# A change to a kernel

A Trainium2 kernel in raw Bass for eight cores. Each change is traced through the code before it is run; then its result is given, and at the end why.

## The inputs

From the reference program:

~~~python
kernel_name = 'mk_conv_seq_d2_conv_nchw64_r2_8c1685'
~~~

The reference program's inputs, by name, type and shape, before any split over the cores:

~~~text
x: float32 [32, 32, 32, 32]
L0_conv_pe_g: float32 [32]
L0_conv_pe_b: float32 [32]
L0_conv_norm1_g: float32 [2, 32]
L0_conv_norm1_b: float32 [2, 32]
L0_conv_qkv_w: float32 [2, 32, 96]
L0_conv_qkv_b: float32 [2, 96]
L0_conv_proj_w: float32 [2, 32, 32]
L0_conv_proj_b: float32 [2, 32]
L0_conv_rpb: float32 [2, 225, 8]
L0_conv_norm2_g: float32 [2, 32]
L0_conv_norm2_b: float32 [2, 32]
L0_conv_fc1_w: float32 [2, 32, 64]
L0_conv_fc1_b: float32 [2, 64]
L0_conv_fc2_w: float32 [2, 64, 32]
L0_conv_fc2_b: float32 [2, 32]
L1_conv_Wg: float32 [16, 32]
L1_conv_bg: float32 [16]
L1_conv_Wz: float32 [32, 16]
L1_conv_bz: float32 [32]
~~~

## The kernel

This version passes the check below. Parts that the changes do not touch are left out, as marked.

~~~python
from contextlib import ExitStack
import numpy as np
import concourse.bass as bass
from concourse import mybir
F32 = mybir.dt.float32
F32R = mybir.dt.float32r
ACT = mybir.ActivationFunctionType
ALU = mybir.AluOpType
AX_X = mybir.AxisListType.X
P = 128
CORES = 8
C, SIDE = 32, 32
QUAD = P // C
IMGS = QUAD
TOK = SIDE * SIDE
WS, SHIFT, NH = 8, 4, 8
HD = C // NH
WTOK = WS * WS
# ... lines 19 to 22 left out
HALF = 512
HALVES = TOK // HALF
UNITS0 = (SIDE // WS) * (SIDE // (2 * WS))
GCOL = 32
EXP_AND_LN, GELU = 6, 10
def shape_constants():
# ... lines 29 to 46 left out
    ind = np.zeros((P, 4, 2, WTOK), f)
# ... lines 48 to 63 left out
    cls = np.zeros((P, 2, WTOK), f)
    off = np.zeros((P, 3, WTOK), f)
# ... lines 66 to 81 left out
    at, spans = 0, {}
# ... lines 83 to 89 left out
def lay_out(w):
# ... lines 91 to 95 left out
        for name, key, at in (("n1g", "norm1_g", 0), ("n1b", "norm1_b", 0), ("n2g", "norm2_g", 0), ("n2b", "norm2_b", 0),
                              ("qb", "qkv_b", 0), ("kb", "qkv_b", C), ("vb", "qkv_b", 2 * C), ("pb", "proj_b", 0),
                              ("f2b", "fc2_b", 0), ("f1b0_", "fc1_b", 0), ("f1b1_", "fc1_b", C)):
# ... lines 99 to 113 left out
    table = w["rpb"].transpose(0, 2, 1)
# ... lines 115 to 118 left out
def build(nc, x, consts, spans, weights, places, biases, out):
    ctx = ExitStack()
    with ctx:
        def sb(name, shape, dt=F32, where=ctx):
            return where.enter_context(nc.sbuf_tensor(name, shape, dt))
        def sem(name):
            return ctx.enter_context(nc.semaphore(name))
        ps = ctx.enter_context(nc.psum_tensor("ps", [P, 8, HALF], F32))
        xa = sb("xa", [P, TOK])
        xb = sb("xb", [P, TOK])
        cst = sb("cst", [P, consts.shape[1]])
        def const(name):
            return cst[:, spans[name][0]:spans[name][1]]
        ident, centre = const("ident"), const("centre")
# ... lines 133 to 135 left out
        def v(name):
            return wts[:, places[name][0]:places[name][1]]
# ... lines 138 to 148 left out
        folds = sb("folds", [P, 2, 6])
        def fold(blk, c):
            return folds[:, blk, c:c + 1]
# ... lines 152 to 171 left out
        sq = sb("sq", [P, HALVES, HALF])
        lnv = sb("lnv", [P, HALVES, HALF])
# ... lines 174 to 179 left out
        cls = sb("cls", [P, P], F32R)
        off = sb("off", [P, 3, WTOK], F32R)
        ind = sb("ind", [P, 4, P], F32R)
        vx = sb("vx", [P, 2, 4, NH, 32])
        hn = sb("hn", [P, TOK])
        hs = sb("hs", [P, 3, P])
        q32 = sb("q32", [P, 2, 2, WTOK])
# ... lines 187 to 192 stand in the diff
        lden = sb("lden", [P, 4 * WTOK])
        rden = sb("rden", [P, 2, 4, WTOK])
        ots = sb("ots", [P, 2, 4, WTOK])
        s_const = sem("s_const")
        s_x = [sem(f"s_x{h}") for h in range(HALVES)]
        s_wts, s_rest, s_bm, s_biask = (
            sem("s_wts"), sem("s_rest"), sem("s_bm"), [sem(f"s_biask{b}") for b in range(2)])
# ... lines 200 to 206 stand in the diff
            for n in "cen al sq var ln rstd norm aff f1 gelu half f2 mres".split()]
        (a_hs, a_qk, a_v, a_q32, a_k32, a_qm, a_kb, a_qx, a_vx, a_mx, a_red, a_mt, a_mxx, a_s, a_exp,
         a_pv, a_nd, a_den, a_ld, a_rden, a_ots, a_pr, a_res, a_kbd) = [sem("a_" + n) for n in (
             "hs qk v q32 k32 qm kb qx vx mx red mt mxx s exp pv nd den ld rden ots pr res kbd".split())]
        (n_hi, n_lo, n_mx, n_red, n_m8, n_mt, n_cr, n_g, n_gv, n_s, n_exp, n_pv, n_y, n_z, n_nd, n_rcp, n_tmp,
         n_res, n_zero) = [sem("n_" + n) for n in (
             "hi lo mx red m8 mt cr g gv s exp pv y z nd rcp tmp res zero".split())]
        n_ops = [sem(f"n_ops{i}") for i in range(QUAD)]
        n_c = [sem(f"n_c{u}") for u in range(HALVES * IMGS)]
        n_first = [sem(f"n_first{n}") for n in range(2)]
        n_xq = [sem(f"n_xq{u}") for u in range(HALVES * IMGS)]
        n_out = [sem(f"n_out{n}") for n in range(2)]
        def after(eng, signal, count):
            if count > 0:
                eng.wait_ge(signal, count)
# ... lines 222 to 224 left out
        share = const("share")
        def half_cols(t, h):
            return t[:, h * HALF:(h + 1) * HALF]
        def turned(h):
            first = h * HALF + SHIFT * SIDE
# ... lines 230 to 233 left out
        def quarter(n, h, j):
            return (h * HALF + j * P + (SHIFT * SIDE if n == 4 else 0)) % TOK
        def centred(pe, n, h, src):
            for j in range(QUAD):
                at = quarter(n, h, j)
                for i in range(QUAD):
                    r = slice(C * i, C * i + C)
                    mm = nc.tensor.matmul(centres[C * j:C * j + C, i], centre[r, r], src[r, at:at + P], start=True, stop=True)
            mm.then_inc(s_cen[h], 1)
        def variances(pe, n, h):
            pe.wait_ge(s_sq[h], n + 1)
            for i in range(QUAD):
                for j in range(QUAD):
                    r = slice(C * j, C * j + C)
# ... lines 248 to 253 stand in the diff
            nc.tensor.matmul(aligned(h), centre, half_cols(xa, h), start=True, stop=True).then_inc(s_al[h], 1)
        def keep_clock(bank, n):
            for _ in range(n):
                nc.tensor.matmul(ps[:, bank, 0:P], centre, centre, start=True, stop=True)
# ... lines 258 to 270 stand in the diff
            count = min(HALF, TOK - at)
            for first, to, size in ((at, 0, count), (0, count, HALF - count)):
                if size:
                    o = slice(h * HALF + to, h * HALF + to + size)
                    op = nc.vector.tensor_tensor(dst[:, o], src[:, first:first + size], rs[:, h, to:to + size], ALU.mult)
            op.then_inc(s_norm[h], 1)
        def embedded(dve, h):
            dve.wait_ge(s_al[h], 1)
            dve.wait_ge(s_rstd[h], 1)
            nc.vector.scalar_tensor_tensor(half_cols(xa, h), aligned(h), v("pe_g"), rs[:, h], ALU.mult, ALU.mult)\
                .then_inc(s_norm[h], 1)
            dve.wait_ge(s_norm[h], 1)
            nc.vector.tensor_scalar(half_cols(xa, h), half_cols(xa, h), v("pe_b"), None, ALU.add).then_inc(s_aff[h], 1)
        def table(number):
# ... lines 285 to 292 stand in the diff
                for f in range(2):
                    r, o = slice(C * i, C * i + C), C * ((i + f) % QUAD)
                    at = 3 * C + C * f
                    mm = nc.tensor.matmul(hidden(h, f)[o:o + C], level[r, blk, at:at + C], half_cols(hn, h)[r],
                                          start=True, stop=True)
            mm.then_inc(s_f1[h], 1)
        def gelu(act, blk, h, f):
            act.wait_ge(s_f1[h], blk + 1)
            nc.scalar.activation(ge[:, h, f, :], hidden(h, f), ACT.Gelu,
                                 bias=fold(blk, 4 + f)).then_inc(s_gelu[h], 1)
        def contract(pe, blk, h):
            pe.wait_ge(s_gelu[h], 2 * blk + 2)
            for first in range(2):
                for i in range(QUAD):
# ... lines 307 to 313 stand in the diff
                    mm.then_inc(s_half[h], 1)
                    pe.wait_ge(s_half[h], blk + 1)
            mm.then_inc(s_f2[h], 1)
        def mlp_residual(dve, blk, h):
            dve.wait_ge(s_f2[h], blk + 1)
            if blk == 1:
                for part in range(2):
                    at = (h * HALF + part * (HALF // 2) + SHIFT * SIDE) % TOK
                    pieces = [(at, 0, min(HALF // 2, TOK - at))]
                    if at + HALF // 2 > TOK:
# ... lines 324 to 335 stand in the diff
            op.then_inc(s_mres[h], 1)
        def strip(blk, it):
            if blk == 0:
                return [(0, WS, WS * it)]
            if it < SIDE // WS - 1:
                return [(0, WS, WS * it + SHIFT)]
            return [(0, SHIFT, SIDE - SHIFT), (SHIFT, SHIFT, 0)]
# ... lines 343 to 349 stand in the diff
            return u % UNITS0 == UNITS0 - 1
        po, pdn = ps[:, 1, 0:256], ps[:, 1, 256:512]
        def ppr(u):
            bank, at = (1, 0) if last_of_block(u) else (0, 3 * P)
# ... lines 354 to 363 left out
        def half_of(blk, u):
            return (u % UNITS0 // 2) // 2 if blk == 0 else min(u % UNITS0 // 2, 1)
# ... lines 366 to 383 stand in the diff
            def max_scores(u, b, at):
                t = TILES[at]
# ... lines 386 to 391 left out
                    if u == u0:
                        pe.wait_ge(a_kbd, blk + 1)
# ... lines 394 to 400 stand in the diff
                for w in range(2):
                    for i in range(IMGS):
# ... lines 403 to 408 stand in the diff
                    nc.tensor.matmul(o, keyhot[:], bst[:, blk], start=False, stop=False)
                    if kind is not None:
                        nc.tensor.matmul(o, cls[:], off[:, kind].unsqueeze(1).broadcast_to([P, NH, WTOK]),
                                         start=False, stop=False)
                    if i == 0:
# ... lines 414 to 419 stand in the diff
                after(pe, a_nd, u)
                after(pe, a_ld, u)
                for i in range(IMGS):
                    for e in range(2):
                        for g in range(4):
                            h = 2 * g + e
                            mm = nc.tensor.matmul(po[32 * g:32 * g + 32, WTOK * i:WTOK * i + WTOK], vx[:, b, i, h, :],
                                                  ex[:, b, i, WTOK * h:WTOK * h + WTOK], start=(e == 0), stop=(e == 1))
                mm.then_inc(a_pv, 1)
            def denominators(u, b):
                pe.wait_ge(a_nd, u + 1)
                nc.tensor.matmul(pdn, const("shift"), nd[:, b].rearrange("p i n -> p (i n)"),
                                 start=True, stop=True).then_inc(a_den, 1)
            def project(u, b, valued):
                pe.wait_ge(a_ots, u + 1)
                pe.wait_ge(a_vx, valued)
                if not last_of_block(u):
                    after(pe, a_res, u)
                for w in range(2):
                    for i in range(IMGS):
# ... lines 440 to 497 stand in the diff
            def queries(u, b):
                act.wait_ge(a_qk, u + 1)
                after(act, a_qm, u - 1)
                after(act, a_qx, u - 1)
                nc.scalar.activation(q32[:, b], pq, ACT.Identity, bias=fold(blk, 0)).then_inc(a_q32, 1)
            def keys(u, b):
                after(act, a_s, 4 * u - 4)
                after(act, a_kb, 2 * u - 2)
                if u == u0 + 2:
                    act.wait_ge(a_kbd, blk + 1)
                nc.scalar.activation(k32[:, b], pk, ACT.Identity, bias=fold(blk, 1)).then_inc(a_k32, 1)
            def max_queries(u, b):
                act.wait_ge(a_q32, u + 1)
                after(act, a_mx, 4 * u - 4)
                for a in range(2):
                    for j in range(2):
                        r = slice(64 * a + C * j, 64 * a + C * j + C)
                        op = nc.scalar.activation(pairs(qm, b, a)[r, :, j], q32[r, b], ACT.Copy)
                op.then_inc(a_qm, 1)
            def exps(u, b, i):
                after(act, a_pv, u - 1)
                act.wait_ge(a_s, 4 * u + i + 1)
                nc.scalar.activation(ex[:, b, i, :], ps[:, EXP_BANKS[i], :], ACT.Exp).then_inc(a_exp, 1)
            def values(u, b):
# ... lines 522 to 532 left out
                op.then_inc(a_vx, 1)
            def sums_copy(u, b):
                act.wait_ge(a_pv, u + 1)
                after(act, a_ots, u - 1)
                nc.scalar.activation(nd[:, b].rearrange("p i n -> p (i n)"), po, ACT.Copy).then_inc(a_nd, 1)
            def invert_sums(u, b):
                act.wait_ge(a_den, u + 1)
                after(act, a_rden, u)
                nc.scalar.activation(lden[:], pdn, ACT.Ln).then_inc(a_ld, 1)
                act.wait_ge(a_ld, u + 1)
                after(act, a_ots, u - 1)
                nc.scalar.activation(rden[:, b].rearrange("p i n -> p (i n)"), lden[:], ACT.Exp, scale=-1.0)\
                    .then_inc(a_rden, 1)
            queries(u0, 0)
            keys(u0, 0)
# ... lines 548 to 583 stand in the diff
            end = u0 + n
            def spread(u, b):
                dve.wait_ge(a_q32, u + 1)
                after(dve, a_s, 4 * u - 4)
                nc.vector.tensor_tensor(
                    qx[:, b], q32[:, b].unsqueeze(2).broadcast_to([P, 2, NH, WTOK]),
                    head8.unsqueeze(1).unsqueeze(3).broadcast_to([P, 2, NH, WTOK]), ALU.mult).then_inc(a_qx, 1)
# ... lines 591 to 606 left out
            def maxima(u, b, at):
                t = TILES[at]
                dve.wait_ge(a_mx, 4 * u + at + 1)
                nc.vector.tensor_reduce(mneg[:, b, NH * t:NH * t + NH],
                                        ps[:, 2 + at % 2, :].rearrange("p (h m) -> p h m", h=NH), AX_X, ALU.max,
# ... lines 612 to 622 stand in the diff
                it, b = divmod(u - u0, 2)
                dve.wait_ge(a_pr, u + 1)
                for w in range(2):
                    window = ppr(u)[:, w, :].rearrange("p (r s) -> p r s", s=WS)
                    for r, count, y in strip(blk, it):
                        at = rows[:, y:y + count, 16 * b + 8 * w:16 * b + 8 * w + 8]
# ... lines 629 to 663 stand in the diff
            blk = u0 // n
            def stage(u, it, keyed):
# ... lines 666 to 676 left out
            def spread(u, b, staged):
                pool.wait_ge(a_k32, u + 1)
                after(pool, a_mx, 4 * u - 4)
                pool.wait_ge(a_hs, staged)
# ... lines 681 to 713 left out
        def settle(dve, op):
            set_steps[0] += 1
            op.then_inc(s_set, 1)
            dve.wait_ge(s_set, set_steps[0])
        def pool_settle(pool, op):
            pool_steps[0] += 1
# ... lines 720 to 730 stand in the diff
                fold_product(blk, c, v(f"rq{blk}")[0:C, c * C:(c + 1) * C], v(f"n1b{blk}")[0:C])
            for f in range(2):
                mm = fold_product(blk, 4 + f, v(f"r1{blk}")[0:C, f * C:(f + 1) * C], v(f"n2b{blk}")[0:C])
# ... lines 734 to 740 stand in the diff
                nc.vector.tensor_scalar(wp[:, blk, j, :], pfold(blk)[:, 16:16 + C], const("jsel")[:, j:j + 1], None, ALU.mult)
            nc.vector.tensor_scalar(fold(blk, 0), pfold(blk)[:, 0:1], v(f"qb{blk}"), SCALE, ALU.add, ALU.mult)
            for c, name in ((1, "kb"), (2, "vb"), (4, "f1b0_"), (5, "f1b1_")):
                op = nc.vector.tensor_scalar(fold(blk, c), pfold(blk)[:, c:c + 1], v(f"{name}{blk}"), None, ALU.add)
# ... lines 745 to 751 stand in the diff
            for n, w in enumerate((wq, wk, wv)):
                op = nc.gpsimd.tensor_tensor(w[:, blk], level[:, blk, C * n:C * n + C].unsqueeze(1).broadcast_to([P, QUAD, C]),
                                             own, ALU.mult)
            op.then_inc(s_wset, 1)
        def gains(pool, blk):
# ... lines 757 to 759 left out
            nc.gpsimd.tensor_scalar(g[:, 3 * C:], v(f"r1{blk}"), v(f"n2g{blk}"), 0.0, ALU.mult, ALU.add).then_inc(s_gain, 1)
        def plevel(blk):
            return ps[:, 1, 256 * blk:256 * blk + 3 * C + HID]
        def level_tensor(pe):
            pe.wait_ge(s_gain, 2)
            for blk in range(2):
                mm = nc.tensor.matmul(plevel(blk), centre, gained[:, blk], start=True, stop=True)
            mm.then_inc(s_lvl, 1)
        def level_copies(act):
            act.wait_ge(s_lvl, 1)
            for blk in range(2):
                nc.scalar.activation(level[:, blk], plevel(blk), ACT.Copy).then_inc(s_level, 1)
# ... lines 772 to 789 left out
        def bias_masked(kind):
            to, plain = bmq[:, kind], byq[:, 1].rearrange("p (h m) -> p h m", h=NH)
# ... lines 792 to 795 left out
        def bias_high(act):
            act.wait_ge(s_byk, 64)
            nc.scalar.activation(bst[:], byk[:], ACT.Copy).then_inc(s_byhi, 1)
        def bias_low(dve):
            dve.wait_ge(s_byhi, 1)
            nc.vector.tensor_tensor(bst[64:P], byk[64:P], bst[64:P].bitcast(F32), ALU.subtract).then_inc(s_bst, 1)
# ... lines 802 to 804 left out
        def bias_rows_plain(sp):
            sp.wait_ge(s_byr, 1)
            for a in range(2):
                other = slice(64 - 64 * a, 128 - 64 * a)
                for b in range(2):
                    to = kbx[other].rearrange("p b (w a) h m -> p b a w (h m)", a=2)[:, b, a]
                    sp.dma_start(to.bitcast(F32), byr[other].unsqueeze(1).broadcast_to([64, 2, NH * WTOK]).bitcast(F32))\
                        .then_inc(s_bk0, 16)
        def bias_rows(sp, b, ws, kind):
            for a in range(2):
                other = slice(64 - 64 * a, 128 - 64 * a)
                to = kbx[other].rearrange("p b (w a) h m -> p b a w (h m)", a=2)[:, b, a, ws]
                biases_of = bmq[other, kind].rearrange("p h m -> p (h m)").unsqueeze(1)\
                    .broadcast_to([64, ws.stop - ws.start, NH * WTOK])
                sp.dma_start(to.bitcast(F32), biases_of.bitcast(F32)).then_inc(s_biask[b], 16)
# ... lines 820 to 827 left out
        def split(dve, h):
# ... lines 829 to 847 left out
        py = ps[:, 6, :]
# ... lines 849 to 866 left out
        def nl_tensor(pe):
            def max_scores(m):
                i, s = divmod(m, 2 * BLOCKS)
                if s == 0:
                    pe.wait_ge(n_ops[i], OPERANDS)
                if m in (AHEAD, BLOCKS):
                    for signal in n_first:
                        pe.wait_ge(signal, 1 + m // BLOCKS)
                after(pe, n_red, m - 2)
                scores(ps[:, m % 3, :], lop[0:P - 1], rop[0:P - 1], i, *block_and_half(m)).then_inc(n_mx, 1)
# ... lines 877 to 884 left out
            def values(i):
                pe.wait_ge(n_cr, 2 * i + 1)
                for m in range(BLOCKS):
                    mm = nc.tensor.matmul(pg[:, m, :], lop[:, i, m * P:(m + 1) * P], gw[:], start=True, stop=True)
                mm.then_inc(n_g, 1)
            def exp_scores(e):
                u, nb = divmod(e, BLOCKS)
                if nb == 0:
                    pe.wait_ge(n_c[u], 16)
                after(pe, n_exp, e - 2)
                scores(ps[:, 3 + e % 3, :], lop, rop, u // 2, nb, u % 2).then_inc(n_s, 1)
# ... lines 896 to 955 left out
            def invert_sums(u, part):
                at = part * P // 2
                if part == 0:
                    dve.wait_ge(n_nd, u + 1)
                    after(dve, n_tmp, u - 1)
                nc.vector.reciprocal(rcp[:, u % 2, at:at + P // 2], nd2[:, u % 2, P + at:P + at + P // 2])\
                    .then_inc(n_rcp, 1)
# ... lines 963 to 1078 left out
        FOLDED = 4
        @block.sync
        def _(sp):
            sp.dma_start(cst[:, 0:FIRST_CONSTS], consts[:, 0:FIRST_CONSTS]).then_inc(s_const, 16)
            sp.dma_start(wts[:], weights).then_inc(s_wts, 16)
            sp.dma_start(cst[:, FIRST_CONSTS:], consts[:, FIRST_CONSTS:]).then_inc(s_rest, 16)
# ... lines 1085 to 1091 left out
            sp.wait_ge(a_mx, 4 * UNITS0)
# ... lines 1093 to 1102 left out
            for n in range(2):
                sp.wait_ge(n_out[n], 16 * QUAD * PARTS // 2)
        @block.gpsimd
        def _(pool):
# ... lines 1107 to 1112 left out
            pool.wait_ge(s_rest, 16)
            weights_pool(pool, 0)
            def between(u):
# ... lines 1116 to 1122 left out
                pool.wait_ge(a_kb, 2 * UNITS0)
                pool.wait_ge(a_hs, UNITS0)
                pool.wait_ge(a_ots, u - 1)
                for n, kind in enumerate(((PLAIN, RIGHT), (BELOW, BOTH))[u - (UNITS0 - 2)]):
                    bias_masked(kind).then_inc(p_mask, 1)
                    pool.wait_ge(p_mask, 2 * (u - (UNITS0 - 2)) + n + 1)
            att_pool(pool, 0, UNITS0, xb, 1, between)
            pool.wait_ge(a_ots, UNITS0)
            value_weights(pool)
            pool.wait_ge(s_gw, 1)
            def rows_beside(u):
                tile, i = ((lop, 1.0), (rop, 0.0))[u % 2], u // 2
                if i < IMGS:
                    pool.wait_ge(a_kb, 2 * min(UNITS0 + u + 3, 2 * UNITS0))
                    pool.wait_ge(a_hs, min(UNITS0 + u + 4, 2 * UNITS0))
                    pool.wait_ge(a_ots, UNITS0 + max(u - 1, 0))
                    nc.gpsimd.memset(tile[0][3 * C:P, i].bitcast(F32), tile[1]).then_inc(n_zero, 1)
                    pool.wait_ge(n_zero, u + 1)
            att_pool(pool, UNITS0, UNITS0, xa, 3, rows_beside)
            nl_pool(pool)
# ... lines 1143 to 1149 stand in the diff
            variances(pe, 0, 0)
            centred_aligned(pe, 0)
# ... lines 1152 to 1182 stand in the diff
            att_tensor(pe, 0, UNITS0, 2, first_scores, xa)
# ... lines 1184 to 1202 stand in the diff
            variances(pe, 4, 1)
            pe.wait_ge(s_ln[1], 5)
            expand(pe, 1, 1)
            pe.wait_ge(n_zero, 2 * IMGS)
# ... lines 1207 to 1215 left out
        def _(act):
            x_q = x.rearrange("i c h w -> (i c) (h w)")
            for h in range(HALVES):
                act.dma_start(half_cols(xa, h), x_q[:, h * HALF:(h + 1) * HALF]).then_inc(s_x[h], 16)
            for r in range(2):
# ... lines 1221 to 1258 stand in the diff
            table(GELU)
            for f in range(2):
                gelu(act, 1, 1, f)
            table(EXP_AND_LN)
            for h in range(HALVES):
                act.wait_ge(s_mres[h], 2)
            nl_scalar(act)
        @block.vector
# ... lines 1267 to 1295 stand in the diff
                maxima_ahead(m)
            mlp_residual(dve, 1, 1)
            rest()
# ... lines 1299 to 1320 left out
~~~

## The check

Each version is built for the chip and then run in the instruction-level simulator with its race detector on. The run must end, and the outputs must be finite and agree with the reference within bounds. A version can fail by a data race, a semaphore race, a deadlock, NaN or inf, wrong values, a read of memory that it has not written, or a refusal by the build. The simulator fills memory that was never written with NaN and refuses most reads of bytes that still belong to an earlier tile.

## Change 1, to the kernel above

~~~diff
--- before.py
+++ after.py
@@ -187,6 +187,7 @@
         k32 = sb("k32", [P, 2, 2, WTOK])
         mxx = sb("mxx", [P, 2, NH, WTOK], F32R)
         mneg = sb("mneg", [P, 2, 32])
+        mrow = sb("mrow", [P, 32])
         ex = sb("ex", [P, 2, 4, HALF])
         e3 = ex[:].rearrange("p b t n -> p (b t) n")
         nd = sb("nd", [P, 2, 4, WTOK])
@@ -200,7 +201,7 @@
         p_set, p_mask, s_onehot, s_ind, s_gw, s_bq0, s_bk0 = [sem(n) for n in (
             "p_set", "p_mask", "s_onehot", "s_ind", "s_gw", "s_bq0", "s_bk0")]
         s_byk, s_byhi, s_bst = sem("s_byk"), sem("s_byhi"), sem("s_bst")
-        s_foldmm, s_fold, s_set = sem("s_foldmm"), sem("s_fold"), sem("s_set")
+        s_foldmm, s_fold, s_set, s_pair = sem("s_foldmm"), sem("s_fold"), sem("s_set"), sem("s_pair")
         s_wset, s_gain, s_lvl, s_level, s_byr = [sem(n) for n in "s_wset s_gain s_lvl s_level s_byr".split()]
         (s_cen, s_al, s_sq, s_var, s_ln, s_rstd, s_norm, s_aff, s_f1, s_gelu, s_half, s_f2, s_mres) = [
             [sem(f"s_{n}{h}") for h in range(HALVES)]
@@ -248,6 +249,43 @@
                     mm = nc.tensor.matmul(spreads[C * i:C * i + C, j], share[r], sq[r, h, i * P:(i + 1) * P],
                                           start=True, stop=True)
             mm.then_inc(s_var[h], 1)
+        def two_banks(at):
+            return ps[:, 2:4, at:at + 2 * P].rearrange("p b (c t) -> p c b t", c=2)
+        pair_steps = [0]
+        def between_pairs(pe, mm):
+            pair_steps[0] += 1
+            mm.then_inc(s_pair, 1)
+            pe.wait_ge(s_pair, pair_steps[0])
+        def centred_pairs(pe, n, h, src):
+            for c in range(2):
+                for j in range(QUAD):
+                    at = quarter(n, h, j)
+                    for i in (2 * c, 2 * c + 1):
+                        r = slice(C * i, C * i + C)
+                        mm = nc.tensor.matmul(ps[C * j:C * j + C, 2 + i % 2, P * c:P * c + P], centre[r, r], src[r, at:at + P],
+                                              start=True, stop=True)
+                if c == 0:
+                    between_pairs(pe, mm)
+            mm.then_inc(s_cen[h], 1)
+        def variances_pairs(pe, n, h):
+            pe.wait_ge(s_sq[h], n + 1)
+            for c in range(2):
+                for i in range(QUAD):
+                    for j in (2 * c, 2 * c + 1):
+                        r = slice(C * j, C * j + C)
+                        mm = nc.tensor.matmul(ps[C * i:C * i + C, 2 + j % 2, 2 * P + P * c:2 * P + P * c + P], share[r],
+                                              sq[r, h, i * P:(i + 1) * P], start=True, stop=True)
+                if c == 0:
+                    between_pairs(pe, mm)
+            mm.then_inc(s_var[h], 1)
+        def squares_pairs(act, n, h):
+            act.wait_ge(s_cen[h], n + 1)
+            nc.scalar.activation(sq[:, h].rearrange("p (c b t) -> p c b t", c=2, b=2), two_banks(0), ACT.Square)\
+                .then_inc(s_sq[h], 1)
+        def logs_pairs(act, n, h):
+            act.wait_ge(s_var[h], n + 1)
+            nc.scalar.activation(lnv[:, h].rearrange("p (c b t) -> p c b t", c=2, b=2), two_banks(2 * P), ACT.Ln,
+                                 bias=const("eps")).then_inc(s_ln[h], 1)
         def aligned(h):
             return ps[:, 2 + h, :]
         def centred_aligned(pe, h):
@@ -258,13 +296,17 @@
         def squares(act, n, h):
             act.wait_ge(s_cen[h], n + 1)
             nc.scalar.activation(sq[:, h].rearrange("p (i t) -> p i t", i=QUAD), centres, ACT.Square).then_inc(s_sq[h], 1)
-        def deviations(act, n, h):
+        def logs(act, n, h):
             act.wait_ge(s_var[h], n + 1)
             nc.scalar.activation(lnv[:, h].rearrange("p (j t) -> p j t", j=QUAD), spreads, ACT.Ln,
                                  bias=const("eps")).then_inc(s_ln[h], 1)
+        def reciprocals(act, n, h):
             act.wait_ge(s_ln[h], n + 1)
             after(act, s_norm[h], n)
             nc.scalar.activation(rs[:, h], lnv[:, h], ACT.Exp, scale=-0.5).then_inc(s_rstd[h], 1)
+        def deviations(act, n, h):
+            logs(act, n, h)
+            reciprocals(act, n, h)
         def normalised(dve, n, h, src, dst):
             dve.wait_ge(s_rstd[h], n + 1)
             at = quarter(n, h, 0)
@@ -285,8 +327,9 @@
             nc.scalar.add_instruction(mybir.InstLoadActFuncSet(name=nc.get_next_instruction_name(), act_func_set_id=number))
         def hidden(h, f):
             return ps[:, (2, 4)[h] + f, :]
-        def folded(h):
-            return ps[:, (2, 6)[h]:(4, 8)[h], 0:HALF // 2]
+        def folded(blk, h):
+            first = 2 if h == 0 or blk == 0 else 6
+            return ps[:, first:first + 2, 0:HALF // 2]
         def expand(pe, blk, h):
             pe.wait_ge(s_norm[h], 2 * blk + 3)
             for i in range(QUAD):
@@ -307,7 +350,7 @@
                     for part in range(2):
                         f = (first + part) % 2
                         g = C * ((i + f) % QUAD)
-                        mm = nc.tensor.matmul(folded(h)[C * i:C * i + C, part], v(f"r2{blk}")[g:g + C, C * f:C * f + C],
+                        mm = nc.tensor.matmul(folded(blk, h)[C * i:C * i + C, part], v(f"r2{blk}")[g:g + C, C * f:C * f + C],
                                               ge[g:g + C, h, f, part * (HALF // 2):(part + 1) * (HALF // 2)],
                                               start=(first == 0), stop=(first == 1))
                 if first == 0:
@@ -324,12 +367,12 @@
                         pieces.append((0, TOK - at, at + HALF // 2 - TOK))
                     for first, to, size in pieces:
                         own = xb[:, first:first + size]
-                        op = nc.vector.scalar_tensor_tensor(own, folded(h)[:, part, to:to + size], v("f2b1"), own, ALU.add, ALU.add)
+                        op = nc.vector.scalar_tensor_tensor(own, folded(blk, h)[:, part, to:to + size], v("f2b1"), own, ALU.add, ALU.add)
                 op.then_inc(s_mres[h], 1)
                 return
             for part in range(2):
                 o = slice(h * HALF + part * (HALF // 2), h * HALF + (part + 1) * (HALF // 2))
-                bank, from_rows, to_rows = [t.rearrange("p (y x) -> p y x", x=SIDE) for t in (folded(h)[:, part], xa[:, o], xb[:, o])]
+                bank, from_rows, to_rows = [t.rearrange("p (y x) -> p y x", x=SIDE) for t in (folded(blk, h)[:, part], xa[:, o], xb[:, o])]
                 for x0, x1, tx in ((SHIFT, SIDE, 0), (0, SHIFT, SIDE - SHIFT)):
                     op = nc.vector.scalar_tensor_tensor(to_rows[:, :, tx:tx + x1 - x0], bank[:, :, x0:x1], v("f2b0"),
                                                         from_rows[:, :, x0:x1], ALU.add, ALU.add)
@@ -343,7 +386,8 @@
         pq = ps[:, 0, 0:P].rearrange("p (w n) -> p w n", w=2)
         pvv = ps[:, 0, P:2 * P].rearrange("p (i g e d) -> p i g e d", i=IMGS, e=2, d=HD)
         pk = ps[:, 0, 2 * P:3 * P].rearrange("p (w n) -> p w n", w=2)
-        mrow = ps[:, 3, 0:32]
+        def turned_rows(u):
+            return mrow[:] if last_of_block(u) else ps[:, 3, 0:32]
         EXP_BANKS = (4, 5, 6, 7)
         TILES = (0, 2, 1, 3)
         def last_of_block(u):
@@ -366,18 +410,21 @@
         def att_tensor(pe, u0, n, mlp, ahead, src):
             blk = u0 // n
             end = u0 + n
+            late_tokens = u0 + 2 if blk == 1 else None
             def values(u, b, keyed):
                 pe.wait_ge(a_hs, u + 1)
                 pe.wait_ge(a_k32, keyed)
                 after(pe, a_vx, u)
+                if u == end - 1:
+                    pe.wait_ge(a_res, u - 2)
                 nc.tensor.matmul(ps[:, 0, P:2 * P], hs[:, u % 3, :], wv[:, blk].rearrange("p i c -> p (i c)"),
                                  start=True, stop=True).then_inc(a_v, 1)
             def queries_keys(u, b):
                 pe.wait_ge(a_hs, u + 1)
                 after(pe, a_k32, u)
                 after(pe, a_qx, u0 + 1 if u == u0 + 1 else 0)
-                after(pe, a_vx, u - 1 if u > u0 + 1 else u)
-                after(pe, a_res, u - 4)
+                after(pe, a_vx, u if u <= u0 + 1 or u == late_tokens else u - 1)
+                after(pe, a_res, u - 3 if u == end - 1 else u - 4)
                 nc.tensor.matmul(ps[:, 0, 0:P], wq[:, blk].rearrange("p i c -> p (i c)"), hs[:, u % 3, :], start=True, stop=True)
                 nc.tensor.matmul(ps[:, 0, 2 * P:3 * P], wk[:, blk].rearrange("p i c -> p (i c)"), hs[:, u % 3, :],
                                  start=True, stop=True).then_inc(a_qk, 1)
@@ -394,7 +441,7 @@
                 after(pe, a_red, 4 * u + at - 1)
                 nc.tensor.matmul(ps[:, 2 + at % 2, :], qm[:, b, t].rearrange("p j n -> p (j n)"),
                                  kbx[:, b, t].rearrange("p h m -> p (h m)"), start=True, stop=True).then_inc(a_mx, 1)
-            def exp_scores(u, b):
+            def exp_scores(u, b, within):
                 pe.wait_ge(a_k32, u + 1)
                 pe.wait_ge(a_qx, u + 1)
                 after(pe, a_exp, 4 * u)
@@ -403,6 +450,7 @@
                         r = slice(C * i, C * i + C)
                         nc.tensor.matmul(ps[WTOK * w:WTOK * w + WTOK, EXP_BANKS[i], :], k32[r, b, w],
                                          qx[r, b, w].rearrange("p h n -> p (h n)"), start=True, stop=False)
+                within(0)
                 kind = masked_kind(u)
                 for i in range(IMGS):
                     o = ps[:, EXP_BANKS[i], :]
@@ -414,6 +462,8 @@
                         pe.wait_ge(a_mxx, u + 1)
                     nc.tensor.matmul(o, ind[:, i], mxx[:, b].rearrange("p h n -> p (h n)"),
                                      start=False, stop=True).then_inc(a_s, 1)
+                    if i == 1:
+                        within(1)
             def sums(u, b):
                 pe.wait_ge(a_exp, 4 * u + 4)
                 pe.wait_ge(a_vx, u + 1)
@@ -440,58 +490,80 @@
                         mm = nc.tensor.matmul(ppr(u)[C * i:C * i + C, w, :], wp[:, blk, w, :], ots[:, b, i, :],
                                               start=True, stop=True)
                 mm.then_inc(a_pr, 1)
+            def first_half_norm(part):
+                if part == 0:
+                    pe.wait_ge(a_res, u0 + n // 2)
+                    centred_pairs(pe, mlp, 0, src)
+                else:
+                    variances_pairs(pe, mlp, 0)
+            def second_half_norm(part):
+                if part == 0:
+                    pe.wait_ge(s_mres[1], 1)
+                    centred_pairs(pe, 3, 1, xb)
+                else:
+                    variances_pairs(pe, 3, 1)
             values(u0, 0, u0)
             queries_keys(u0, 0)
             ahead(0)
-            queries_keys(u0 + 1, 1)
             if blk == 0:
                 pe.wait_ge(s_bk0, 64)
-            for at in range(4):
-                max_scores(u0, 0, at)
-                if at == 1:
-                    ahead(1)
+            max_scores(u0, 0, 0)
+            max_scores(u0, 0, 1)
+            ahead(1)
+            max_scores(u0, 0, 2)
+            max_scores(u0, 0, 3)
+            queries_keys(u0 + 1, 1)
             ahead(2)
             for u in range(u0, end):
                 b = u % 2
+                late = u >= end - 3
+                waiting = late_tokens is not None and u == u0
+                if u == end - 2:
+                    exp_scores(u, b, first_half_norm)
+                elif waiting:
+                    exp_scores(u, b, second_half_norm)
+                else:
+                    exp_scores(u, b, lambda part: None)
+                if late:
+                    project(u - 2, b, u + 1)
                 if u == end - 1:
                     denominators(u - 1, 1 - b)
+                    contract(pe, blk, 0)
+                    sums(u, b)
+                    break
+                if u == end - 2:
                     pe.wait_ge(s_ln[0], mlp + 1)
-                exp_scores(u, b)
-                if u + 1 < end:
-                    max_scores(u + 1, 1 - b, 0)
-                    max_scores(u + 1, 1 - b, 1)
-                else:
+                if waiting:
+                    pe.wait_ge(s_ln[1], 4)
+                max_scores(u + 1, 1 - b, 0)
+                max_scores(u + 1, 1 - b, 1)
+                if u + 2 < end and not waiting:
+                    queries_keys(u + 2, b)
+                max_scores(u + 1, 1 - b, 2)
+                if u > u0:
+                    denominators(u - 1, 1 - b)
+                values(u + 1, 1 - b, u + 2 if waiting else min(u + 3, end))
+                max_scores(u + 1, 1 - b, 3)
+                if blk == 0 and u == u0:
+                    pe.wait_ge(s_fold, FOLDED)
+                sums(u, b)
+                if waiting:
+                    queries_keys(u + 2, b)
+                if u - 2 >= u0 and not late:
+                    project(u - 2, b, min(u + 2, end))
+                if u == end - 2:
                     pe.wait_ge(a_red, 4 * end)
                     expand(pe, blk, 0)
-                if u + 2 < end:
-                    queries_keys(u + 2, b)
-                if u + 1 < end:
-                    max_scores(u + 1, 1 - b, 2)
-                    if u > u0:
-                        denominators(u - 1, 1 - b)
-                    if u == end - 2:
-                        pe.wait_ge(a_exp, 4 * u + 4)
-                        pe.wait_ge(a_res, u0 + n // 2)
-                        centred(pe, mlp, 0, src)
-                    values(u + 1, 1 - b, min(u + 3, end))
-                    if u == end - 2:
-                        variances(pe, mlp, 0)
-                    max_scores(u + 1, 1 - b, 3)
-                sums(u, b)
-                if u - 2 >= u0:
-                    project(u - 2, b, min(u + 2, end))
+            if blk == 0:
+                pe.wait_ge(s_mres[0], 1)
+                centred(pe, 3, 0, xb)
             denominators(end - 1, 1)
+            if blk == 0:
+                variances(pe, 3, 0)
             project(end - 2, 0, end)
-            keep_clock(7, 4)
-            contract(pe, blk, 0)
-            keep_clock(7, 3)
-            pe.wait_ge(s_mres[0], blk + 1)
-            if blk == 0:
-                centred(pe, 3, 0, xb)
             project(end - 1, 1, end)
             if blk == 0:
-                variances(pe, 3, 0)
-            keep_clock(3, 2)
+                keep_clock(3, 2)
         def att_scalar(act, u0, n, mlp, ahead):
             blk = u0 // n
             end = u0 + n
@@ -548,36 +620,53 @@
             max_queries(u0, 0)
             ahead(0)
             values(u0, 0)
+            ahead(1)
             queries(u0 + 1, 1)
             keys(u0 + 1, 1)
             max_queries(u0 + 1, 1)
-            ahead(1)
+            def staged(u, b):
+                queries(u, b)
+                keys(u, b)
             for u in range(u0, end):
                 b = u % 2
-                if u == end - 1:
+                waiting = blk == 1 and u == u0
+                if u == end - 2:
+                    squares_pairs(act, mlp, 0)
+                if waiting:
+                    squares_pairs(act, 3, 1)
+                for i in range(IMGS):
+                    if i == 2 and u == end - 2:
+                        logs_pairs(act, mlp, 0)
+                    if i == 2 and waiting:
+                        logs_pairs(act, 3, 1)
+                    exps(u, b, i)
+                if u == end - 2:
+                    reciprocals(act, mlp, 0)
+                if waiting:
+                    reciprocals(act, 3, 1)
+                if u + 2 < end and not waiting:
+                    staged(u + 2, b)
+                if u > u0:
                     invert_sums(u - 1, 1 - b)
-                for i in range(IMGS):
-                    exps(u, b, i)
-                if u + 2 < end:
-                    queries(u + 2, b)
-                    keys(u + 2, b)
-                if u == end - 2:
-                    squares(act, mlp, 0)
-                if u0 < u < end - 1:
-                    invert_sums(u - 1, 1 - b)
-                if u == end - 2:
-                    deviations(act, mlp, 0)
                 if u + 1 < end:
                     values(u + 1, 1 - b)
-                if u + 2 < end:
+                if u + 2 < end and not waiting:
                     max_queries(u + 2, b)
-                if u == end - 1:
+                if u == end - 2:
                     table(GELU)
                 sums_copy(u, b)
-            for f in range(2):
-                gelu(act, blk, 0, f)
-            table(EXP_AND_LN)
+                if waiting:
+                    staged(u + 2, b)
+                    max_queries(u + 2, b)
+                if u == end - 2:
+                    for f in range(2):
+                        gelu(act, blk, 0, f)
+                    table(EXP_AND_LN)
+            if blk == 0:
+                squares(act, 3, 0)
             invert_sums(end - 1, 1)
+            if blk == 0:
+                deviations(act, 3, 0)
         def att_vector(dve, u0, n, tokens, mlp, ahead):
             rows = tokens[:].rearrange("p (y x) -> p y x", x=SIDE)
             blk = u0 // n
@@ -612,11 +701,11 @@
                                         negate=True).then_inc(a_red, 1)
             def max_spread(u, b):
                 dve.wait_ge(a_red, 4 * u + 4)
-                nc.vector.transpose(mrow, mneg[:, b]).then_inc(a_mt, 1)
+                nc.vector.transpose(turned_rows(u), mneg[:, b]).then_inc(a_mt, 1)
                 dve.wait_ge(a_mt, u + 1)
                 after(dve, a_s, 4 * u - 4)
                 nc.vector.tensor_tensor(mxx[:, b].rearrange("p h (s n) -> p (h s) n", s=2),
-                                        mrow.unsqueeze(1).broadcast_to([P, 2 * NH, 32]),
+                                        turned_rows(u).unsqueeze(1).broadcast_to([P, 2 * NH, 32]),
                                         const("hsel").unsqueeze(2).broadcast_to([P, 2 * NH, 32]),
                                         ALU.mult).then_inc(a_mxx, 1)
             def residual(u):
@@ -629,35 +718,37 @@
                         op = nc.vector.scalar_tensor_tensor(at, window[:, r:r + count], fold(blk, 3), at,
                                                             ALU.add, ALU.add)
                 op.then_inc(a_res, 1)
-            ahead(0)
             first_keys(u0)
             first_queries(u0)
-            ahead(3)
+            ahead(0)
             for at in range(4):
                 maxima(u0, 0, at)
-                if at == 1:
-                    ahead(4)
+            max_spread(u0, 0)
             ahead(1)
-            max_spread(u0, 0)
-            ahead(2)
             for u in range(u0, end):
                 b = u % 2
-                if u == end - 1:
-                    normalised(dve, mlp, 0, tokens, hn)
-                if u - 3 >= u0:
+                if u0 <= u - 3 and u < end - 2:
                     residual(u - 3)
                 if u + 1 < end:
                     spread(u + 1, 1 - b)
+                if u >= end - 3:
+                    residual(u - 2)
+                if u + 1 < end:
                     for at in range(4):
+                        if u == end - 2 and at == 3:
+                            normalised(dve, mlp, 0, tokens, hn)
                         maxima(u + 1, 1 - b, at)
+                        if u == u0 and at == 0:
+                            ahead(2)
                     max_spread(u + 1, 1 - b)
-            residual(end - 3)
-            residual(end - 2)
             mlp_residual(dve, blk, 0)
+            if blk == 1:
+                split(dve, 0)
             dve.wait_ge(a_rden, end)
             dve.wait_ge(a_nd, end)
             dve.wait_ge(a_ots, end - 1)
             nc.vector.tensor_tensor(ots[:, 1], nd[:, 1], rden[:, 1], ALU.mult).then_inc(a_ots, 1)
+            residual(end - 2)
             residual(end - 1)
         def att_pool(pool, u0, n, normed, norm, between):
             rows = normed[:].rearrange("p (y x) -> p y x", x=SIDE)
@@ -720,11 +811,13 @@
             op.then_inc(p_set, 1)
             pool.wait_ge(p_set, pool_steps[0])
         def pfold(blk):
-            return ps[:, 2, 64 * blk:64 * blk + 64]
+            return ps[:, 3, 64 * blk:64 * blk + 64]
         def fold_product(blk, to, w, vector):
             for i in range(QUAD):
                 mm = nc.tensor.matmul(pfold(blk)[C * i:C * i + C, to:to + 1], w, vector, start=True, stop=True)
             return mm
+        def pvalue(blk):
+            return ps[:, 1, 200 + 256 * blk:201 + 256 * blk]
         def fold_tensor(blk):
             nc.tensor.matmul(pfold(blk)[:, 16:16 + C], const("sel")[0:C, :], v(f"rp{blk}")[0:C, :], start=True, stop=True)
             for c in range(3):
@@ -734,7 +827,10 @@
             mm.then_inc(s_foldmm, 1)
         def fold_values(pe, blk):
             pe.wait_ge(s_fold, 2)
-            fold_product(blk, 8, v(f"rp{blk}")[0:C, :], folds[0:C, blk, 2:3]).then_inc(s_foldmm, 1)
+            for i in range(QUAD):
+                mm = nc.tensor.matmul(pvalue(blk)[C * i:C * i + C], v(f"rp{blk}")[0:C, :], folds[0:C, blk, 2:3],
+                                      start=True, stop=True)
+            mm.then_inc(s_foldmm, 1)
         def fold_vector(dve, blk):
             dve.wait_ge(s_foldmm, 2)
             for j in range(2):
@@ -745,7 +841,7 @@
             op.then_inc(s_fold, 1)
         def fold_last(dve, blk):
             dve.wait_ge(s_foldmm, 4)
-            nc.vector.tensor_scalar(fold(blk, 3), pfold(blk)[:, 8:9], v(f"pb{blk}"), None, ALU.add).then_inc(s_fold, 1)
+            nc.vector.tensor_scalar(fold(blk, 3), pvalue(blk), v(f"pb{blk}"), None, ALU.add).then_inc(s_fold, 1)
         def weights_pool(pool, blk):
             own = img4.unsqueeze(2).broadcast_to([P, QUAD, C])
             pool.wait_ge(s_level, blk + 1)
@@ -1143,7 +1239,7 @@
         @block.tensor
         def _(pe):
             pe.wait_ge(s_const, CONST_LOADED)
-            keep_clock(1, 8)
+            keep_clock(1, 2)
             pe.wait_ge(s_x[0], 16)
             centred(pe, 0, 0, xa)
             keep_clock(1, 1)
@@ -1152,31 +1248,32 @@
             pe.wait_ge(s_x[1], 16)
             pe.wait_ge(s_ln[0], 1)
             centred(pe, 0, 1, xa)
-            keep_clock(1, 1)
+            level_tensor(pe)
+            pe.wait_ge(s_rest, 16)
+            for blk in range(2):
+                fold_tensor(blk)
+            pe.wait_ge(s_aff[0], 1)
+            pe.wait_ge(s_sq[1], 1)
+            centred(pe, 1, 0, xa)
+            keep_clock(2, 1)
+            variances(pe, 1, 0)
+            pe.wait_ge(s_ln[0], 2)
             variances(pe, 0, 1)
+            pe.wait_ge(s_fold, 2)
             centred_aligned(pe, 1)
-            level_tensor(pe)
-            pe.wait_ge(s_aff[0], 1)
-            pe.wait_ge(s_ln[1], 1)
-            centred(pe, 1, 0, xa)
-            pe.wait_ge(s_rest, 16)
-            fold_tensor(0)
-            variances(pe, 1, 0)
-            fold_tensor(1)
-            pe.wait_ge(s_aff[1], 1)
-            pe.wait_ge(s_ln[0], 2)
-            centred(pe, 1, 1, xa)
+            pe.wait_ge(s_level, 2)
             pe.wait_ge(s_wset, 1)
             def first_scores(step):
                 if step == 0:
-                    variances(pe, 1, 1)
+                    pe.wait_ge(s_aff[1], 1)
+                    pe.wait_ge(s_ln[1], 1)
+                    centred(pe, 1, 1, xa)
                     for blk in range(2):
                         fold_values(pe, blk)
-                    pe.wait_ge(s_level, 2)
-                    keep_clock(1, 3)
                     pe.wait_ge(s_onehot, 1)
-                    pe.wait_ge(s_fold, FOLDED)
-                elif step == 2:
+                elif step == 1:
+                    variances(pe, 1, 1)
+                else:
                     pe.wait_ge(s_ind, 1)
                     pe.wait_ge(s_bst, 1)
                     pe.wait_ge(s_ln[1], 2)
@@ -1184,19 +1281,17 @@
             pe.wait_ge(a_res, UNITS0)
             pe.wait_ge(s_ln[0], 4)
             centred(pe, 2, 1, xa)
-            variances(pe, 2, 1)
             pe.wait_ge(s_wset, 2)
             def second_half(step):
                 if step == 0:
+                    variances(pe, 2, 1)
+                    keep_clock(3, 3)
+                elif step == 1:
                     pe.wait_ge(s_ln[1], 3)
                     expand(pe, 0, 1)
-                elif step == 1:
+                else:
+                    pe.wait_ge(a_mxx, UNITS0 + 1)
                     contract(pe, 0, 1)
-                else:
-                    pe.wait_ge(s_mres[1], 1)
-                    centred(pe, 3, 1, xb)
-                    variances(pe, 3, 1)
-                    pe.wait_ge(s_ln[1], 4)
             att_tensor(pe, UNITS0, UNITS0, 4, second_half, xb)
             pe.wait_ge(a_res, 2 * UNITS0)
             centred(pe, 4, 1, xb)
@@ -1221,38 +1316,34 @@
                 act.dma_start(byq[64 * r:64 * r + 64, 0], biases[0, 0]).then_inc(s_bq0, 16)
             table(EXP_AND_LN)
             act.wait_ge(s_const, CONST_LOADED)
-            for h in range(HALVES):
-                squares(act, 0, h)
-                deviations(act, 0, h)
+            squares(act, 0, 0)
+            deviations(act, 0, 0)
+            squares(act, 0, 1)
+            level_copies(act)
             squares(act, 1, 0)
-            level_copies(act)
             deviations(act, 1, 0)
-            squares(act, 1, 1)
-            deviations(act, 1, 1)
+            deviations(act, 0, 1)
+            act.wait_ge(s_rest, 16)
+            bias_high(act)
+            nc.scalar.activation(ind[:], const("ind").rearrange("p (t n) -> p t n", t=4), ACT.Copy).then_inc(s_ind, 1)
             act.wait_ge(s_fold, 1)
             act.wait_ge(s_onehot, 1)
             def first_constants(step):
-                if step:
-                    return
-                act.wait_ge(s_rest, 16)
-                bias_high(act)
-                nc.scalar.activation(ind[:], const("ind").rearrange("p (t n) -> p t n", t=4), ACT.Copy).then_inc(s_ind, 1)
-                nc.scalar.activation(cls[:], const("cls"), ACT.Copy)
-                nc.scalar.activation(off[:], const("off").rearrange("p (t n) -> p t n", t=3), ACT.Copy)
+                if step == 0:
+                    squares(act, 1, 1)
+                    nc.scalar.activation(cls[:], const("cls"), ACT.Copy)
+                    nc.scalar.activation(off[:], const("off").rearrange("p (t n) -> p t n", t=3), ACT.Copy)
+                    deviations(act, 1, 1)
             att_scalar(act, 0, UNITS0, 2, first_constants)
-            squares(act, 3, 0)
-            deviations(act, 3, 0)
             squares(act, 2, 1)
-            deviations(act, 2, 1)
             def second_half(step):
                 if step == 0:
+                    deviations(act, 2, 1)
+                else:
                     table(GELU)
                     for f in range(2):
                         gelu(act, 0, 1, f)
                     table(EXP_AND_LN)
-                else:
-                    squares(act, 3, 1)
-                    deviations(act, 3, 1)
             att_scalar(act, UNITS0, UNITS0, 4, second_half)
             squares(act, 4, 1)
             deviations(act, 4, 1)
@@ -1267,29 +1358,28 @@
         def _(dve):
             attention_onehots(dve)
             dve.wait_ge(s_wts, 16)
-            for h in range(HALVES):
-                embedded(dve, h)
+            embedded(dve, 0)
             dve.wait_ge(s_rest, 16)
-            normalised(dve, 1, 0, xa, xb)
             for blk in range(2):
                 fold_vector(dve, blk)
-            normalised(dve, 1, 1, xa, xb)
+            normalised(dve, 1, 0, xa, xb)
+            embedded(dve, 1)
+            bias_low(dve)
             def first_folds(step):
-                if step == 4:
-                    bias_low(dve)
-                elif step == 3:
+                if step == 1:
+                    normalised(dve, 1, 1, xa, xb)
                     for blk in range(2):
                         fold_last(dve, blk)
             att_vector(dve, 0, UNITS0, xa, 2, first_folds)
             normalised(dve, 3, 0, xb, xa)
-            normalised(dve, 2, 1, xa, hn)
             def second_half(step):
-                if step == 1:
+                if step == 0:
+                    normalised(dve, 2, 1, xa, hn)
+                elif step == 1:
                     mlp_residual(dve, 0, 1)
-                elif step == 2:
+                else:
                     normalised(dve, 3, 1, xb, xa)
             att_vector(dve, UNITS0, UNITS0, xb, 4, second_half)
-            split(dve, 0)
             normalised(dve, 4, 1, xb, hn)
             maxima_ahead, rest = nl_vector(dve)
             for m in range(AHEAD - 1):
~~~

### Trace

1. The hunks in order.
 - New SBUF tile `mrow` [P,32]. New semaphore `s_pair`.
 - New `centred_pairs`, `variances_pairs`, `squares_pairs`, `logs_pairs` over PSUM banks 2 and 3. `deviations` is split into `logs` and `reciprocals`.
 - `folded(blk, h)`: block 0, half 1 now uses banks 2, 3; block 1, half 1 keeps 6, 7.
 - `turned_rows(u)`: SBUF for the last unit of a block, bank 3 columns 0:32 otherwise.
 - `att_tensor`: new waits on `a_res` and `a_vx`; `exp_scores` takes `within`; the norm of half 0 moves inside unit `end-2`, and the norm of half 1 into the first unit of block 1.
 - `att_scalar`, `att_vector`: matching reorders; `residual(u-2)` comes early for late units; `split` moves in.
 - `pfold` moves from bank 2 to bank 3; new `pvalue` in bank 1, columns 200 and 456.
 - Preambles of tensor, scalar and vector are reordered.

2. Preamble, bank 3. `fold_tensor` writes `pfold` in bank 3, `fold_vector` reads it and raises `s_fold`. `aligned(1)` is also bank 3. Could it overwrite the folds? `pe.wait_ge(s_fold, 2)` stands directly before `centred_aligned(pe, 1)`. Closed. `keep_clock(2, 1)` writes bank 2, whose `aligned(0)` was read by `embedded(dve, 0)`; `s_aff[0]` at 1 precedes it.

3. `pvalue`. Columns 200 and 456 of bank 1 lie beside `plevel`, whose width is `3 * C + HID`. Bank 1 is read by `level_copies`; `pe.wait_ge(s_level, 2)` precedes `fold_values`. `fold_last` waits `s_foldmm` at 4: two from `fold_tensor`, two from `fold_values`. It runs at `ahead(1)` of the vector engine, and PE issues `fold_values` at `ahead(0)`. The later `FOLDED` wait on PE stands before `sums(0)`, the first writer of `po` in bank 1. Closed.

4. Row tiles in the pair functions. With `c == 0`, rows i=0,1 go to banks 2,3; with `c == 1`, rows i=2,3 go to the same banks. The Trainium skill's PSUM page says different row tiles must not write one bank at once. `between_pairs` attaches `s_pair` to the last matmul and waits for it; matmuls complete in order, so all of `c == 0` has landed. `variances_pairs` uses columns 256:512 and starts after `s_sq`, so both centring groups are finished and squared. Closed.

5. `folded(0, 1)` in banks 2, 3. `contract(pe, 0, 1)` runs at step 2 after `a_mxx >= UNITS0 + 1`, that is after the maxima and spread of unit 8. `mlp_residual(dve, 0, 1)` reads it and raises `s_mres[1]`; `second_half_norm` waits for that before `centred_pairs(pe, 3, 1, xb)`. The vector engine issues `mlp_residual` after `max_spread(u0, 0)`, so banks 2, 3 have no reader left in this case. `s_ln[1]` at 4 then guards `max_scores`. Closed.

6. The other use, `first_half_norm` at `u == end - 2`. Block 0: UNITS0 = 4 * 2 = 8, so u = 6. `exp_scores(6)` waits `a_k32 >= 7`, `a_qx >= 7`, `a_exp >= 24`, writes banks 4 to 7, then calls `within(0)`. That waits `a_res >= 0 + 8 // 2 = 4` and issues `centred_pairs(pe, 2, 0, xa)`, which writes banks 2 and 3, columns 0:256. `pe.wait_ge(a_mxx, u + 1)` stands later, in the second loop. Who still reads banks 2, 3 for unit 6?
 - PE iteration 5 issued `max_scores(6, ., 0..3)`, at banks 2, 3, 2, 3.
 - The last of them waits `a_red >= 4*6+3-1 = 26`, so only maxima 0 and 1 of unit 6 are known finished. The maxima of at=2 (bank 2) and at=3 (bank 3) are not.
 - `max_spread(6)` also writes and reads `turned_rows(6)`, which is `ps[:, 3, 0:32]`, since unit 6 is not last of its block.

7. Does `a_res >= 4` imply these? DVE iteration u = 5: `u0 <= 2` and `5 < 6` give `residual(2)`; then `spread(6)`, which raises `a_qx` to 7; then `u >= end - 3` is 5 >= 5, giving `residual(3)`, which raises `a_res` to 4. Only after that come `maxima(6, ., 0..3)` and `max_spread(6)`. Both PE waits on DVE, `a_qx` 7 and `a_res` 4, are met before these reads.

8. Could another wait imply them? Between `max_scores(6, ., 3)` and `exp_scores(6)` PE runs `sums(5)`: `a_exp >= 24`, `a_vx >= 6`, `a_nd >= 5`, `a_ld >= 5`.
 - `a_exp` 24 needs `a_s` 24, which needs `a_mxx` 6, not 7.
 - `values(6, ., 8)` earlier needs `a_k32` 8; `keys(7)` waits `a_s >= 24` and `a_kb >= 12`. `queries(7)` waits `a_qx >= 6`.
 - `project(3)` needs the sums of unit 3 only. `a_pr` feeds `residual(3)`, already before the maxima.
 - The pool side's `spread` waits `a_k32`, `a_mx`, `a_hs`. Its left out lines would have to depend on unit 6's maxima to help, and the printed PE waits ask for counts of earlier units only.
 The removed block had `pe.wait_ge(a_exp, 4 * u + 4)` before `centred`, at 28, which needs every `a_s` of unit 6 and so `a_mxx` 7. Nothing printed replaces it.

9. Is the overlap also real in time? After `a_mxx` reaches 6, ACT runs the four exps of unit 5, about 4 * (186 + 427) ns. In the same span DVE has residuals, a 1024-element `spread`, four 512-element reductions and the transpose, about 1.04 ns per element plus overhead, which is longer. PE can therefore write banks 2, 3 while DVE still reduces them. This is a PE write against a VectorE read in one bank and quadrant, which the PSUM page calls a collision, over the same bytes. `max_spread(6)` can likewise overwrite centred data in bank 3.

10. Progress up to there. `squares_pairs` stands before `exps(6, ., 0)` and needs `s_cen[0]`; `within(0)` comes before any `a_s` of unit 6, so no cycle. `logs_pairs` stands at i == 2; `within(1)` comes after i = 1's `a_s`. `values(7)` waits `a_res >= 5`: `residual(4)` stands in DVE iteration 6, and its `project(4)` is issued before. `normalised` before at == 3 needs only `reciprocals`, which comes after exps of unit 6. No deadlock appears.

11. Block 1 repeats step 6 at u = 14 with `a_res >= 12`: `residual(11)` again precedes `maxima(14, ...)`. Same fault.

12. Ranking. The only fault found is the unordered write of banks 2 and 3 by `centred_pairs` at unit 6 against the last maxima and `max_spread(6)`. No wait orders the pair on any schedule, and block 0 meets it first. Wrong values would come from the same accesses, but the race detector should stop first. The forecast is a data race.

Verdict before the run: it fails with a data race (chance of passing: 8 in 100).

### Result

The version failed with a data race.

~~~text
PsumBankConflict: PSUM bank conflict (core 0): PE WRITE(ps) and the earlier DVE READ(ps) both use PSUM bank 2, partitions 0-31, and nothing orders them: the earlier instruction is DVE instruction #84 and engine PE is only synchronized with DVE instructions through #83.
Prior Instruction I-4291 : DVE TensorReduce wait:S[a_mx]>=27 out=[dt.float32@mneg_set+8:[[64, 128], [1, 8]]] in=[dt.float32@ps_set+1024:[[4096, 128], [64, 8], [1, 64]]] op=AluOpType.max axis=AxisListType.X negate=True  update:S[a_red]++1
Current Instruction I-1348 :  PE Matmult wait:S[a_res]>=4 out=[dt.float32@ps_set+1024:[[4096, 32], [1, 128]]] in=[dt.float32@xa_set:[[1024, 32], [1, 128]], dt.float32@cst_set:[[1793, 32], [1, 32]]] start_tensor_calc=True stop_tensor_calc=True tile_size=(32, 32) tile_position=(0, 0) 
~~~

## Trying a fix

Step 6 found this: the PE write behind `a_res` >= 4 is `centred_pairs` in bank 2, and DVE #84, behind `a_mx` >= 27, is unit 6's maximum at=2. Waiting there for `a_mxx` at `end - 1` covers both banks and `max_spread`, and mends block 1 too.

~~~diff
--- before.py
+++ after.py
@@ -494,4 +494,5 @@
                 if part == 0:
                     pe.wait_ge(a_res, u0 + n // 2)
+                    pe.wait_ge(a_mxx, end - 1)
                     centred_pairs(pe, mlp, 0, src)
                 else:
~~~

At 7 and 15, `a_mxx` follows every vector read of banks 2 and 3 for that unit. The same count is waited for later in the same `exp_scores`, with no signal in between that the vector engine needs, so no new deadlock should arise. The other bank handovers recount cleanly. The remaining risk is a hidden second fault, likeliest around the earlier `split` or the reordered preamble, whose helpers are partly left out. Chance of passing: 77 in 100.

The patched version passed the check.

The run confirms the cause and the count: no race, deadlock or wrong value remains in the simulator; the patched version was not run on a chip. The wait cures the fault. It gives up the freedom of `centred_pairs` to start before unit 6's, or unit 14's, `max_spread` has finished. It also holds back the matmuls that follow `within(0)` and stood ahead of the old `a_mxx` wait, such as the first one with `keyhot`, because the tensor engine runs its stream in order. The early norm inside `exp_scores` stays. The risk that the forecast saw in `split` and the preamble did not come true.

## Why change 1 failed

The rule comes from the message and the Trainium skill's PSUM page: two engines on one bank and quadrant must be ordered. Before the change this norm was issued after all of `exp_scores`, which waits for `a_mxx`, and behind the wait on `a_exp` that was removed. It also wrote `centres`, whose definition is left out but which `centred` indexes with four values of `i`, and not the two banks that `centred_pairs` names. The change therefore did two things at once: it aimed the norm at banks 2 and 3, which the maxima and `max_spread` read, and it issued the norm before the wait for `a_mxx`. On a chip an overlap would raise `PSUM_COLLISION` or spoil data; how often is not run.

The trace in hindsight. Steps 6 to 8 decided it, and the message confirms their pair and counts.

Step 8 is false in "`project(3)` needs the sums of unit 3 only": it also waits `a_vx` at 6 and `a_res` at 3. It is false again in "the printed PE waits ask for counts of earlier units only": `exp_scores(6)` waits `a_k32` and `a_qx` at 7, both unit 6. Neither implies the maxima, so the finding stands.

Step 9 was an estimate of time, not run; the detector needs only the missing order. Step 8 left the Pool lines open as left out; the message settles that they give no order. The patched version settles steps 10 and 11: no deadlock, and block 1's same gap is closed by `end - 1` = 15.

To carry over. When work moves ahead of a wait or to another PSUM bank, list the other engines' accesses to the bank it now writes. For each such engine, check that some wait before the write implies that its last earlier access there has finished: the wait may count that access itself or something ordered after it.
